# A change to a kernel

A Trainium2 kernel in raw Bass. Each change is traced through the code before it is run; then its result is given, and at the end why.

## The inputs

The reference program's inputs, by name, type and shape:

~~~text
x: float32 [32, 128, 128]
ctx_1024: float32 [32, 128, 128]
L0_attn_ddlerp_w: float32 [128, 128]
L0_attn_mix_r: float32 [128]
L0_attn_mix_k: float32 [128]
L0_attn_mix_v: float32 [128]
L0_attn_mix_g: float32 [128]
L0_attn_mix_w: float32 [128]
L0_attn_r_w: float32 [128, 128]
L0_attn_k_w: float32 [128, 128]
L0_attn_v_w: float32 [128, 128]
L0_attn_g_w: float32 [128, 128]
L0_attn_w_w: float32 [128, 128]
L0_attn_out_w: float32 [128, 128]
L0_attn_gn_weight: float32 [128]
L0_attn_gn_bias: float32 [128]
L0_xattn_wq_w: float32 [128, 1024]
L0_xattn_wq_b: float32 [1024]
L0_xattn_wk_w: float32 [128, 1024]
L0_xattn_wk_b: float32 [1024]
L0_xattn_wv_w: float32 [128, 1024]
L0_xattn_wv_b: float32 [1024]
L0_xattn_mk: float32 [1, 128, 1024]
L0_xattn_mv: float32 [1, 128, 1024]
L0_xattn_wo_w: float32 [1024, 128]
L0_xattn_wo_b: float32 [128]
L0_ffn_router_w: float32 [8, 128]
L0_ffn_w1: float32 [8, 512, 128]
L0_ffn_b1: float32 [8, 512]
L0_ffn_w2: float32 [8, 128, 512]
L0_ffn_b2: float32 [8, 128]
L1_attn_mask: int32 [2, 256]
L1_attn_Wq: float32 [128, 128]
L1_attn_Wk: float32 [128, 128]
L1_attn_Wv: float32 [128, 128]
L1_attn_gq: float32 [8]
L1_attn_bq: float32 [8]
L1_attn_gk: float32 [8]
L1_attn_bk: float32 [8]
L1_attn_Wo: float32 [128, 128]
L1_attn_bo: float32 [128]
L1_xattn_W_proj: float32 [128, 128]
L1_xattn_b_proj: float32 [128]
L1_ffn_weight: float32 [128, 128]
L1_ffn_bias: float32 [128]
L1_ffn_delta_w: float32 [128, 4]
L1_ffn_delta_act: float32 [1]
~~~

## The kernel

This version passes the check below. Parts that the changes do not touch are left out, as marked.

~~~python
from contextlib import ExitStack
import concourse.bass as bass
from concourse import mybir
F32 = mybir.dt.float32
BF16 = mybir.dt.bfloat16
U32 = mybir.dt.uint32
I32 = mybir.dt.int32
ALU = mybir.AluOpType
ACT = mybir.ActivationFunctionType
AX = mybir.AxisListType
D = 128
T = 128
SEQS = 32
GS = 4
# ... lines 15 to 17 left out
DH = D // H
DK = 64
# ... lines 20 to 26 left out
NEG = -1e30
EXP_MHALF = 0.6065306597126334
LN2 = 0.6931471805599453
ROUND = 1.5 * 2.0 ** 23
BLK = 32
NB = D // BLK
def bcast(ap, axis, n):
    shape = list(ap.shape)
    shape.insert(axis, n)
    return ap.unsqueeze(axis).to_broadcast(shape)
KEPT_SEMS = ("ld_a", "ld_b", "ld_m")
SEMS = (
    "su_set", "su_dve", "su_act", "su_pe",
    "in_x", "in_ctx", "in_ctxT", "in_ctP", "st_r", "st_v", "rep_r0", "rep_r1", "rep_v0", "rep_v1", "st_out",
    "ln_st", "ln_mv", "ln_ve", "ln_rs",
    "a_xn", "b_xn", "c_xn", "d_xn", "e_xn", "f_xn", "b_xtp", "c_xtp", "d_xtp", "e_xtp",
    "b_xt", "c_xt", "d_xt", "e_xt",
# ... lines 44 to 50 stand in the diff
    "f_xq", "f_tp", "f_t", "f_mm", "f_yb", "f_y",
)
def decoder(nc, d):
    ctx = ExitStack()
    with ctx:
        def sb(name, shape, dt=F32):
            return ctx.enter_context(nc.sbuf_tensor(name, shape, dt))
        S = {n: ctx.enter_context(nc.semaphore(n)) for n in SEMS}
        nums = [s.num for s in S.values()]
        for n in KEPT_SEMS:
            S[n] = ctx.enter_context(nc.semaphore(n))
        assert max(nums) - min(nums) == len(nums) - 1
        all_sems = range(min(nums), max(nums) + 1)
        P = ctx.enter_context(nc.psum_tensor("P", [128, 8, 512], F32))
        ident = sb("ident", [128, 128])
        identb = sb("identb", [128, 128], BF16)
        maskf = sb("maskf", [128, 2, 128])
# ... lines 68 to 70 left out
        mhalf = sb("mhalf", [128, GS])
# ... lines 72 to 83 left out
        wo = sb("wo", [128, 8, 128])
        rw = sb("rw", [128, E])
        w1 = sb("w1", [128, E * FC, 128])
        b1 = sb("b1", [128, E * FC])
        w2 = sb("w2", [128, E * FC, 128])
        b2 = sb("b2", [E, 128])
        wD = sb("wD", [128, 3 * 128])
        wDo = sb("wDo", [128, 128])
        gbqk = sb("gbqk", [128, 4])
        wE = sb("wE", [128, 128])
        bias4 = sb("bias4", [128, 4, 128])
        wf = sb("wf", [128, 128])
        wqT = sb("wqT", [128, 128])
        dlt = sb("dlt", [128, 5])
        sfac = sb("sfac", [128, 5])
        pol = sb("pol", [128, 5])
        xin = sb("xin", [128, GS, 128])
        ctk = sb("ctk", [128, GS, 128])
        ctT = sb("ctT", [128, N])
# ... lines 103 to 112 stand in the diff
        QT, KT, V = big1, big2, big3
        Vt = V[:, :, :].rearrange("p a n -> p (a n)").rearrange("p (b n) -> p b n", b=GS)
        hT = big1[:, :, :].rearrange("p (e c) n -> p e c n", e=2)
        R8, KV = big2, big3
        lerp = sb("lerp", [128, 5, N])
        aw = sb("aw", [128, 8, N])
        kM = aw[:, 0:4, :].rearrange("p a n -> p (a n)").rearrange("p (b h n) -> p b h n", b=2, h=8)
        XS = sb("XS", [128, GS, T + 1])
        vm = sb("vm", [128, GS, 4, 128])
        pr = sb("pr", [128, 3, 1024])
        ptS = sb("ptS", [128, 2, 1024])
        oT = sb("oT", [128, 2, 8, 128])
        nm = sb("nm", [128, 3, 8])
        rs = sb("rs", [128, 3, 8])
        ri = sb("ri", [128, 3, 8])
        hn_m = sb("hn_m", [128, 128])
        hn_v = sb("hn_v", [128, 128])
# ... lines 130 to 146 left out
        xnA = lerp[:, 0, :].rearrange("p (b n) -> p b n", b=GS)
        xTb = lerp[:, 2, :]
        ctP = lerp[:, 4, :]
        xf = lerp[:, 3, :].rearrange("p (b n) -> p b n", b=GS)
# ... lines 151 to 153 left out
        def link(eng, ins):
            dve_steps[0] += 1
            ins.then_inc(S["dve"], 1)
            eng.wait_ge(S["dve"], dve_steps[0])
        def quantise_parts(eng, dst, src, n, factor):
            nb = n * NB
            v = [t[:, 0:n, :].rearrange("p b (k c) -> p (b k) c", c=BLK) for t in (q1, q2, q3)]
            s = src.rearrange("p b (k c) -> p (b k) c", c=BLK)
            o = dst.rearrange("p b (k c) -> p (b k) c", c=BLK)
            am, sc, rc = amax[:, 0:nb], scl[:, 0:nb], rscl[:, 0:nb]
            def scale():
                link(eng, nc.vector.tensor_reduce(am, s, AX.X, ALU.max, apply_absolute_value=True))
                link(eng, nc.vector.tensor_scalar(am, am, 1e-30, None, ALU.max))
                link(eng, nc.vector.tensor_scalar(sc.bitcast(U32), am.bitcast(U32), 0x7F800000, None,
                                                  ALU.bitwise_and))
                if n == 1:
                    link(eng, nc.vector.tensor_tensor(sc, sc, factor, ALU.mult))
# ... lines 171 to 198 stand in the diff
                dve.wait_ge(S["ln_st"], GS * s + b + 1)
                nc.vector.bn_aggr(mvs[:, k, b, :], st[:, k, b, :]).then_inc(S["ln_mv"], 1)
            for b in seqs:
                dve.wait_ge(S["ln_mv"], GS * s + b + 1)
                nc.vector.tensor_scalar(ve[:, k, b:b + 1], mvs[:, k, b, 1:2], LN_EPS, None, ALU.add)\
                  .then_inc(S["ln_ve"], 1)
# ... lines 205 to 214 stand in the diff
                                        ALU.subtract, ALU.mult).then_inc(S[done], 1)
        ALL = range(GS)
        def layer_norm(dve, s, src, dst, done):
            ln_heads(dve, s, ALL, src)
            ln_tails(dve, s, ALL, src, dst, done)
        def inv_sqrt(dve, v, y, t):
            link(dve, nc.vector.tensor_scalar(t.bitcast(I32), v.bitcast(I32), 1, None,
                                              ALU.arith_shift_right))
            link(dve, nc.vector.tensor_scalar(y.bitcast(I32), t.bitcast(I32), -1.0, float(0x5F3759DF),
                                              ALU.mult, ALU.add))
            for _ in range(3):
                link(dve, nc.vector.scalar_tensor_tensor(out=t, in0=y, scalar=-0.5, in1=y,
                                                         op0=ALU.mult, op1=ALU.mult))
                link(dve, nc.vector.tensor_tensor(t, t, v, ALU.mult))
                link(dve, nc.vector.scalar_tensor_tensor(out=y, in0=t, scalar=1.5, in1=y,
                                                         op0=ALU.add, op1=ALU.mult))
        def head_norm(dve, dst, sq, src, g, eps):
# ... lines 232 to 235 left out
            link(dve, nc.vector.tensor_reduce(m3, src, AX.X, ALU.add))
            link(dve, nc.vector.tensor_scalar(m, m, 1.0 / DH, None, ALU.mult))
            link(dve, nc.vector.tensor_tensor(dst, src, bcast(m3, 3, DH), ALU.subtract))
            link(dve, nc.vector.tensor_tensor(sq, dst, dst, ALU.mult))
# ... lines 240 to 242 left out
            return nc.vector.tensor_tensor(dst, dst, bcast(y3, 3, DH), ALU.mult)
        def xn_transposes(pe, stage, bank):
            pe.wait_ge(S[stage + "_xn"], GS)
            for b in range(GS):
                m = nc.tensor.transpose(P[:, bank, b * T:(b + 1) * T], xn[:, b, :], ident[:, :])
            m.then_inc(S[stage + "_xtp"], 1)
        def xn_channel(act, stage, bank, dst):
            act.wait_ge(S[stage + "_xtp"], 1)
            nc.scalar.copy(dst, P[:, bank, :]).then_inc(S[stage + "_xt"], 1)
# ... lines 252 to 257 left out
        def a_tensor_norm(pe):
            pe.wait_ge(S["a_xn"], GS)
            for b in range(GS):
                m = nc.tensor.transpose(a_bank(0)[:, b * T:(b + 1) * T], xnA[:, b, :], ident[:, :])
            m.then_inc(S["a_pe"], 1)
        def a_tensor_dd(pe):
            pe.wait_ge(S["a_read"], 1)
            nc.tensor.matmul(a_bank(1), wA[:, 0, :], XS[:, :, 0:T], start=True, stop=True).then_inc(S["a_pe"], 1)
        def a_tensor_mix(pe, i):
            a_use(pe, 2 + i)
            pe.wait_ge(S["a_lerp"], i + 1)
            nc.tensor.matmul(a_bank(2 + i), wA[:, 1 + i, :], lerp[:, i, :], start=True,
                             stop=True).then_inc(S["a_pe"], 1)
        def a_tensor_g(pe):
            a_use(pe, 6)
            pe.wait_ge(S["a_lerp"], 5)
            for b in range(GS):
                m = nc.tensor.matmul(a_bank(6)[:, b * T:(b + 1) * T], lerp[:, 4, b * T:(b + 1) * T],
                                     wA[:, 5, :], start=True, stop=True)
            m.then_inc(S["a_pe"], 1)
# ... lines 278 to 299 left out
        def a_scalar_norm(act):
            a_got(act, 0)
            nc.scalar.copy(XS[:, :, 1:T + 1], b3(a_bank(0))).then_inc(S["a_read"], 1)
        def a_scalar_dd(act):
            a_got(act, 1)
            nc.scalar.activation(aw[:, 0, :], a_bank(1), ACT.Tanh).then_inc(S["a_read"], 1)
            act.wait_ge(S["a_read"], 2)
            nc.scalar.activation(aw[:, 1, :], aw[:, 0, :], ACT.Tanh, scale=0.5).then_inc(S["a_th"], 1)
        def a_scalar_r(act):
            a_got(act, 2)
            nc.scalar.copy(aw[:, 2, :], a_bank(2)).then_inc(S["a_read"], 1)
        def a_scalar_v(act):
            a_got(act, 3)
            nc.scalar.copy(aw[:, 6, :], a_bank(3)).then_inc(S["a_read"], 1)
        def a_scalar_k(act):
            a_got(act, 4)
            nc.scalar.copy(aw[:, 0, :], a_bank(4)).then_inc(S["a_read"], 1)
        def a_scalar_w(act):
            a_got(act, 5)
            nc.scalar.activation(aw[:, 1, :], a_bank(5), ACT.Tanh, scale=0.5).then_inc(S["a_read"], 1)
        def a_scalar_g(act):
            a_got(act, 6)
            nc.scalar.activation(aw[:, 4, :], a_bank(6), ACT.Tanh, scale=0.5).then_inc(S["a_g"], 1)
            nc.scalar.copy(aw[:, 5, :], a_bank(6)).then_inc(S["a_read"], 1)
        def a_scalar_o(act):
            a_got(act, 7)
            nc.scalar.copy(aw[:, 7, :], a_bank(7)).then_inc(S["a_read"], 1)
        def a_scalar_og(act):
            a_got(act, 8)
            nc.scalar.copy(aw[:, 5, :], a_bank(8)).then_inc(S["a_read"], 1)
        def a_sync(sp, beside_b):
# ... lines 331 to 334 left out
            if beside_b:
                sp.wait_ge(S["b_pv"], B_UNITS)
# ... lines 337 to 353 left out
        def a_vector_factor(dve):
            dve.wait_ge(S["a_th"], 1)
            nc.vector.tensor_scalar(aw[:, 4, :], aw[:, 1, :], -0.5, 0.5, ALU.mult, ALU.add).then_inc(S["a_fac"], 1)
# ... lines 357 to 365 left out
        def a_vector_mix(dve, lo, hi):
            dve.wait_ge(S["a_dif"], 3)
            for i in range(lo, hi):
                nc.vector.scalar_tensor_tensor(out=lerp[:, i, :], in0=aw[:, 3, :], scalar=mix[:, i:i + 1],
                                               in1=aw[:, 4, :], op0=ALU.mult, op1=ALU.add).then_inc(S["a_lerp"], 1)
        def a_vector_decay(dve):
            dve.wait_ge(S["a_read"], 6)
            link(dve, nc.vector.tensor_scalar(aw[:, 1, :], aw[:, 1, :], 0.5 * EXP_MHALF, 0.5 * EXP_MHALF,
                                              ALU.mult, ALU.add))
            nc.vector.memset(b3(aw[:, 1, :])[:, :, 0:1], 0.0).then_inc(S["a_dec"], 1)
            dve.wait_ge(S["a_dec"], 1)
# ... lines 377 to 388 left out
        def a_vector_add(dve, j):
            m = nc.vector.tensor_tensor(aw[:, 3, :], KV[:, 0, :] if j == 1 else aw[:, 3, :], KV[:, j, :], ALU.add)
            if j == DH - 1:
                m.then_inc(S["a_o"], 1)
            else:
                link(dve, m)
        def a_vector_norm(dve):
            dve.wait_ge(S["a_read"], 8)
            o4 = aw[:, 7, :].rearrange("p (b g c) -> p b g c", b=GS, c=DH)
            w4 = aw[:, 2, :].rearrange("p (b g c) -> p b g c", b=GS, c=DH)
            dve.wait_ge(S["st_r"], 16)
            link(dve, head_norm(dve, o4, w4, o4, H, GN_EPS))
            link(dve, nc.vector.tensor_tensor(b3(aw[:, 7, :]), b3(aw[:, 7, :]), bcast(gnw[:, :], 1, GS), ALU.mult))
            link(dve, nc.vector.tensor_tensor(b3(aw[:, 7, :]), b3(aw[:, 7, :]), bcast(gnb[:, :], 1, GS), ALU.add))
            nc.vector.tensor_tensor(aw[:, 4, :], aw[:, 7, :], aw[:, 5, :], ALU.mult).then_inc(S["a_og"], 1)
        def a_vector_out(dve):
            dve.wait_ge(S["a_pe"], 10)
# ... lines 406 to 422 stand in the diff
            for c in range(lo, hi):
                if c >= 6:
                    pe.wait_ge(S["b_q"], c - 1)
                elif c < 4 and beside_c:
                    pe.wait_ge(S["c_acc"], E + c)
                nc.tensor.matmul(P[:, q_bank(c), :], wq[:, c * 128:(c + 1) * 128], xTb, start=True, stop=True)\
                  .then_inc(S["b_qp"], 1)
        def b_tensor_keys(pe, lo, hi):
            for c in range(lo, hi):
                if c >= 2:
                    pe.wait_ge(S["b_k"], c - 1)
                else:
                    pe.wait_ge(S["b_q"], c + 7)
                nc.tensor.matmul(P[:, 6 + c % 2, :], wk[:, c * 128:(c + 1) * 128], ctP, start=True, stop=True)\
                  .then_inc(S["b_kp"], 1)
        VB = {0: 4, 1: 5, 2: 7, 3: 7, 4: 7, 5: 0, 6: 1, 7: 2}
        def b_tensor_values(pe, chunks, before=3):
# ... lines 440 to 446 left out
                  .then_inc(S["b_vp"], 1)
        def b_scalar_keys(act, lo, hi):
            for c in range(lo, hi):
                act.wait_ge(S["b_kp"], c + 1)
                nc.scalar.activation(KT[:, c, :], P[:, 6 + c % 2, :], ACT.Identity, bias=bqk[:, 1, c:c + 1])\
                  .then_inc(S["b_k"], 1)
        def b_scalar_queries(act, lo, hi):
            for c in range(lo, hi):
                act.wait_ge(S["b_qp"], 1 + c)
                nc.scalar.activation(QT[:, c, :], P[:, q_bank(c), :], ACT.Identity, bias=bqs[:, c:c + 1],
                                     scale=DK ** -0.5).then_inc(S["b_q"], 1)
        def b_vector_values(dve, chunks, before=3):
            for c in chunks:
                b, half = c // 2, c % 2
                dve.wait_ge(S["b_vp"], 1 + c if c < 3 else c - 2 + before)
                nc.vector.tensor_tensor(Vt[:, b, half * 512:(half + 1) * 512], P[:, VB[c], :],
                                        bv[:, half * 512:(half + 1) * 512], ALU.add).then_inc(S["b_v"], 1)
# ... lines 464 to 470 stand in the diff
                else:
# ... lines 472 to 480 stand in the diff
                    pe.wait_ge(S["b_exp"], i - 1)
                for cc in range(2):
                    for hh in range(2):
                        bank = P[:, 2 * (i % 2) + hh, :]
                        rows = slice(64 * hh, 64 * hh + 64)
                        q = QT[rows, c0 + cc, b * T:(b + 1) * T]
                        nc.tensor.matmul(bank[:, cc * KEYS:cc * KEYS + T], q, KT[rows, c0 + cc, b * T:(b + 1) * T],
                                         start=True, stop=True)
                        m = nc.tensor.matmul(bank[:, cc * KEYS + T:(cc + 1) * KEYS], q, mkT[rows, c0 + cc, :],
                                             start=True, stop=True)
                m.then_inc(S["b_s"], 1)
            def transposes(i):
                pe.wait_ge(S["b_norm"], i + 1)
                if i == 0:
                    pe.wait_ge(S["b_v"], 3)
                if i >= 1:
                    pe.wait_ge(S["b_pts"], i)
                for h in range(4):
                    for kb in range(2):
                        m = nc.tensor.transpose(P[:, 4 + kb, h * T:(h + 1) * T],
# ... lines 501 to 514 stand in the diff
                        for hh in range(2):
                            head = 2 * (c0 + cc) + hh
                            src = Vt[:, b, head * DK:(head + 1) * DK] if kb == 0 else mv[:, head * DK:(head + 1) * DK]
                            h = 2 * hh + cc
                            m = nc.tensor.matmul(out[64 * hh:64 * hh + 64, cc * T:(cc + 1) * T], src,
                                                 ptS[:, i % 2, (kb * 4 + h) * T:(kb * 4 + h + 1) * T],
# ... lines 521 to 528 stand in the diff
                m.then_inc(S["b_wo"], 1)
            for i in range(B_UNITS + LAG_PV):
                if i < B_UNITS:
                    scores(i)
                u = i - LAG_PV
                if u % 4 == 0 and u >= 4:
                    project(u // 4 - 1)
                if 0 <= i - LAG_PT < B_UNITS:
                    transposes(i - LAG_PT)
                if i >= LAG_PV:
                    values(u)
# ... lines 540 to 562 stand in the diff
                        e = nc.scalar.activation(pr[:, i % 3, h * KEYS:(h + 1) * KEYS],
                                                 P[:, 2 * (i % 2) + h // 2, (h % 2) * KEYS:(h % 2 + 1) * KEYS],
                                                 ACT.Exp, bias=nm[:, i % 3, h:h + 1],
                                                 accum_out=rs[:, i % 3, h:h + 1])
                    e.then_inc(S["b_exp"], 1)
                if i in beside:
                    beside[i]()
        def b_vector(dve, s, prev, nxt):
# ... lines 571 to 585 stand in the diff
                    ln_heads(dve, s["F"], ALL, y)
            beside.update({0: lambda: b_vector_values(dve, (0,)), 1: second_beside})
            nc.vector.tensor_tensor(x[:, :, :], xin[:, :, :], bcast(bias4[:, 0, :], 1, GS), ALU.add)\
              .then_inc(S["b_x"], 1)
            dve.wait_ge(S["b_x"], 1)
            def row_max(i):
                dve.wait_ge(S["b_s"], i + 1)
                if i >= 3:
                    dve.wait_ge(S["b_exp"], i - 2)
                nc.vector.tensor_reduce(nm[:, i % 3, 0:4],
                                        P[:, 2 * (i % 2):2 * (i % 2) + 2, :].rearrange("p a (h k) -> p (a h) k", k=KEYS),
                                        AX.X, ALU.max, negate=True).then_inc(S["b_max"], 1)
            def normalise(i):
                dve.wait_ge(S["b_exp"], i + 1)
                link(dve, nc.vector.reciprocal(ri[:, i % 3, 0:4], rs[:, i % 3, 0:4]))
                for h in range(4):
# ... lines 602 to 642 stand in the diff
                    m = nc.tensor.matmul(P[:, 5, b * E:(b + 1) * E], xT[:, b * T:(b + 1) * T], rw[:, :],
                                         start=True, stop=True)
                m.then_inc(S["c_lg"], 1)
            def up(e):
                for c in range(FC):
                    n = e * FC + c
                    if n >= 4:
                        pe.wait_ge(S["c_h"], n - 3)
                    nc.tensor.matmul(P[:, n % 4, :], w1[:, n, :], xT[:, :], start=True, stop=True)\
                      .then_inc(S["c_w1"], 1)
            def down(e):
                pe.wait_ge(S["c_h"], FC * (e + 1))
                if e >= 2:
                    pe.wait_ge(S["c_acc"], e - 1)
                for b in range(GS):
                    bank = b if e == E - 1 else 4 + e % 2
                    for c in range(FC):
# ... lines 660 to 674 left out
            m.then_inc(S["c_gtp"], 1)
            down(1)
            pe.wait_ge(S["c_gt"], 1)
            for b in range(GS):
                m = nc.tensor.matmul(P[:, 6, b * T:(b + 1) * T], gT[:, b * T:(b + 1) * T], b2[:, :],
                                     start=True, stop=True)
            m.then_inc(S["c_b2"], 1)
            for e in range(3, E):
                up(e)
                if nxt and e == 6:
                    a_tensor_og(pe)
                down(e - 1)
                if nxt and e == 4:
                    a_tensor_o(pe)
                if nxt and e == 6:
                    a_tensor_out(pe)
            if nxt:
# ... lines 692 to 698 stand in the diff
                    act.wait_ge(S["c_w1"], n + 1)
                    if e >= 2:
                        act.wait_ge(S["c_w2"], e - 1)
                    nc.scalar.activation(hT[:, e % 2, c, :], P[:, n % 4, :], ACT.Gelu,
                                         bias=b1[:, n:n + 1]).then_inc(S["c_h"], 1)
            act.wait_ge(S["ld_m"], 16 * len(loads_m))
            hidden(0)
            hidden(1)
            act.wait_ge(S["c_thin"], 1)
            nc.scalar.activation(rank[:, :, :], lg[:, :, :], ACT.Tanh).then_inc(S["c_th"], 1)
            hidden(2)
            act.wait_ge(S["c_gtp"], 1)
            nc.scalar.copy(gT[:, :], P[0:E, 6, :]).then_inc(S["c_gt"], 1)
            for e in range(3, E):
                if nxt and e == 5:
                    if prev:
                        act.wait_ge(S["st_out"], 16)
# ... lines 716 to 721 left out
        def c_vector(dve, s, nxt):
# ... lines 723 to 739 left out
            dve.wait_ge(S["c_xn"], GS)
# ... lines 741 to 781 left out
            if nxt:
                a_vector_out(dve)
                dve.wait_ge(S["a_x"], 1)
                layer_norm(dve, s["B"], xin, xn, "b_xn")
            add(6)
            dve.wait_ge(S["c_acc"], E - 1)
            for b in range(GS):
# ... lines 789 to 793 left out
                ln_heads(dve, s["D"], [b], x)
            if nxt:
                dve.wait_ge(S["b_xtp"], 1)
            ln_tails(dve, s["D"], ALL, x, xn, "d_xn")
        D_UNITS = 2 * GS
        H_UNITS = 2 * D_UNITS
        h_order = [(kind, n) for n in range(2 * GS) for kind in ("pv", "wo")]
        h_ring = {key: k for k, key in enumerate(h_order)}
        h_bank = P[:, 6, 0:T]
        def h_tensor(pe, nxt):
# ... lines 804 to 834 left out
            def values(i):
                e, n, r = i // D_UNITS, i // 2, i % 2
                k0 = h_ring[("pv", n)]
# ... lines 838 to 853 left out
            def project(n):
                pe.wait_ge(S["h_ring"], h_ring[("wo", n)])
                nc.tensor.matmul(h_bank, oT[:, n % 2, 0, :], (wE if n >= GS else wDo)[:, :],
                                 start=True, stop=True).then_inc(S["h_wo"], 1)
            for i in range(H_UNITS + LAG_PV):
                if i < H_UNITS:
                    scores(i)
                u = i - LAG_PV
                if u % 2 == 0 and u >= 2:
                    project(u // 2 - 1)
                if 0 <= i - LAG_PT < H_UNITS:
                    transposes(i - LAG_PT)
                if i >= LAG_PV:
# ... lines 867 to 870 left out
                if i == LAG_PV - 1 and nxt:
# ... lines 872 to 879 left out
        def h_scalar(act):
            for i in range(H_UNITS + LAG_PT):
                if i >= LAG_PT:
                    u = i - LAG_PT
# ... lines 884 to 887 left out
                    nc.scalar.copy(ptS[:, u % 2, 0:banks.shape[1]], banks).then_inc(S["h_pts"], 1)
# ... lines 889 to 898 left out
        def h_vector(dve, s, nxt):
# ... lines 900 to 916 left out
            def read_outputs(n):
# ... lines 918 to 920 left out
                nc.vector.tensor_copy(oT[:, n % 2, 0, :], h_bank).then_inc(S["h_ring"], 1)
            def read_projected(n):
# ... lines 923 to 926 left out
                if n < GS:
                    dve.wait_ge(S["h_ring"], h_ring[("wo", n)] + 1)
                    ln_heads(dve, s["E"], [b], x)
            def normalised(b):
                ln_tails(dve, s["E"], [b], x, xn, "e_xn")
                dve.wait_ge(S["e_xn"], b + 1)
                link(dve, nc.vector.tensor_tensor(x[:, b, :], x[:, b, :], bias4[:, 2, :], ALU.add))
            for i in range(H_UNITS + LAG_PV):
# ... lines 935 to 938 left out
                if LAG_PT <= i < H_UNITS + LAG_PT and i % 2 == 0:
                    copy_transposes(i - LAG_PT)
# ... lines 941 to 944 left out
                if i >= LAG_PV and i % 2 == 0:
# ... lines 946 to 1005 left out
        def d_scalar(act, prev, nxt):
# ... lines 1007 to 1011 left out
            if prev:
# ... lines 1013 to 1019 left out
            nc.scalar.activation(kTd, P[:, 5, :], ACT.Identity, bias=gbqk[:, 3:4], scale=gbqk[:, 2:3])\
              .then_inc(S["d_k"], 1)
            act.wait_ge(S["d_qkp"], 2)
            nc.scalar.activation(qT, P[:, 4, :], ACT.Identity, bias=gbqk[:, 1:2], scale=gbqk[:, 0:1])\
# ... lines 1024 to 1044 left out
        def e_tensor(pe, i, nxt):
            if 6 <= i < 6 + 2 * GS and i % 2 == 0:
# ... lines 1047 to 1052 left out
                nc.tensor.transpose(P[:, 7, b * T:(b + 1) * T], xn[:, b, :], ident[:, :]).then_inc(S["e_xtp"], 1)
        def e_scalar(act, b):
            act.wait_ge(S["e_xtp"], b + 1)
            nc.scalar.activation(xT[:, b * T:(b + 1) * T], P[:, 7, b * T:(b + 1) * T], ACT.Copy,
                                 scale=DH ** -0.5).then_inc(S["e_xt"], 1)
        def f_tensor_transposes(pe):
            pe.wait_ge(S["f_xq"], 1)
            for b in range(GS):
                m = nc.tensor.transpose(P[:, 7, b * T:(b + 1) * T], xf[:, b, :], ident[:, :])
            m.then_inc(S["f_tp"], 1)
        def f_tensor_product(pe):
            pe.wait_ge(S["f_t"], 1)
            for b in range(GS):
                m = nc.tensor.matmul(P[:, 7, b * T:(b + 1) * T], xfT[:, b * T:(b + 1) * T], wqT[:, :],
                                     start=True, stop=True)
            m.then_inc(S["f_mm"], 1)
        def f_scalar(act):
            act.wait_ge(S["f_tp"], 1)
            nc.scalar.copy(xfT, P[:, 7, :]).then_inc(S["f_t"], 1)
        def f_vector_norm(dve, s):
            ln_tails(dve, s["F"], ALL, y, xf, "f_xn")
            dve.wait_ge(S["f_xn"], GS)
# ... lines 1075 to 1077 left out
        def f_vector_out(dve):
            dve.wait_ge(S["f_mm"], 1)
            dve.wait_ge(S["f_yb"], 1)
            nc.vector.tensor_tensor(y, y, P[:, 7, :].rearrange("p (b n) -> p b n", b=GS), ALU.add)\
              .then_inc(S["f_y"], 1)
# ... lines 1083 to 1092 left out
        loads_b = [
            (wk, d["wk"]), (wq, d["wq"]), (wv, d["wv"]), (bv, bcast(d["bv"], 0, 128)),
            (mkT, d["mkT"].rearrange("(c p) m -> p c m", p=128)),
            (mv, d["mv"]), (wo, d["wo"].rearrange("(c p) n -> p c n", p=128)),
# ... lines 1097 to 1103 left out
        def load(eng, loads, sem):
            with nc.allow_non_contiguous_dma(reason="weights, once"):
                for dst, src in loads:
                    eng.dma_start(dst[tuple(slice(None) for _ in dst.shape)], src).then_inc(S[sem], 16)
        with nc.Block() as block:
            @block.sync
            def _(sp):
                sp.dma_start(xin[:, :, :], d["x"][0:GS].rearrange("b t c -> t b c")).then_inc(S["in_x"], 16)
# ... lines 1112 to 1120 left out
            def _(pool):
                ln_pow(pool, 0, ALL)
                a_gpsimd_diff(pool)
                a_gpsimd(pool)
                ln_pow(pool, 1, ALL)
            @block.tensor
            def _(pe):
                pe.wait_ge(S["ld_a"], 16 * len(loads_a))
                a_tensor_norm(pe)
                a_tensor_dd(pe)
                for i in range(4):
                    a_tensor_mix(pe, i)
                a_tensor_g(pe)
                pe.wait_ge(S["su_dve"], 1)
                nc.tensor.transpose(P[:, 5, 0:128], xf[:, 0, :], ident[:, :]).then_inc(S["su_pe"], 1)
# ... lines 1136 to 1146 left out
            def _(act):
                act.wait_ge(S["ld_a"], 16 * len(loads_a))
                nc.scalar.mul(bqs[:, :], bqk[:, 0, :], DK ** -0.5)
                nc.scalar.activation(pol[:, :], dlt[:, :], ACT.Tanh, scale=4.0).then_inc(S["su_act"], 1)
                a_scalar_norm(act)
                a_scalar_dd(act)
                a_scalar_r(act)
                a_scalar_v(act)
                a_scalar_k(act)
                a_scalar_w(act)
                a_scalar_g(act)
                act.wait_ge(S["su_pe"], 1)
                nc.scalar.copy(wqT[:, :], P[:, 5, 0:128])
# ... lines 1160 to 1166 left out
            def _(dve):
                nc.vector.memset(XS[:, :, :], 0.0).then_inc(S["su_set"], 1)
                nc.vector.memset(mhalf[:, :], -0.5).then_inc(S["su_set"], 1)
# ... lines 1170 to 1172 left out
                layer_norm(dve, 0, xin, xnA, "a_xn")
                dve.wait_ge(S["ld_a"], 16 * len(loads_a))
                a_vector_factor(dve)
                a_vector_mix(dve, 0, 5)
                a_vector_decay(dve)
# ... lines 1178 to 1186 left out
                link(dve, nc.vector.memset(sfac[:, :], 1.0))
                for k in range(9, 0, -1):
                    link(dve, nc.vector.scalar_tensor_tensor(out=sfac[:, :], in0=sfac[:, :], scalar=1.0 / k,
                                                             in1=dlt[:, :], op0=ALU.mult, op1=ALU.mult))
                    link(dve, nc.vector.tensor_scalar(sfac[:, :], sfac[:, :], 1.0, None, ALU.add))
                link(dve, nc.vector.tensor_scalar(sfac[:, :], sfac[:, :], 0.25, None, ALU.mult))
                quantise(dve, xf[:, 0:1, :], wf[:, :].unsqueeze(1), 1, sfac[:, 0:4]).then_inc(S["su_dve"], 1)
# ... lines 1194 to 1201 left out
                layer_norm(dve, 1, xin, xn, "b_xn")
# ... lines 1203 to 1205 left out
        def group(g, prev, nxt):
            dve_steps[0] = 0
            s = {n: k for k, n in enumerate(("F" if prev else "") + ("ACBDE" if nxt else "CDE"))}
            with nc.Block() as block:
                @block.sync
                def _(sp):
# ... lines 1212 to 1215 left out
                    if nxt:
                        following = bass.ds(g * GS + GS, GS)
                        sp.wait_ge(S["b_x"], 1)
                        sp.dma_start(xin[:, :, :], d["x"][following].rearrange("b t c -> t b c"))\
                          .then_inc(S["in_x"], 16)
                    if prev:
# ... lines 1222 to 1227 left out
                    if prev:
                        sp.wait_ge(S["st_out"], 16)
                @block.gpsimd
                def _(pool):
                    if prev:
                        ln_pow(pool, s["F"], ALL)
                        f_gpsimd_bias(pool)
                    if nxt:
                        ln_pow(pool, s["A"], ALL)
                        ln_pow(pool, s["C"], [0])
                        a_gpsimd_diff(pool)
                        ln_pow(pool, s["C"], [1, 2, 3])
                    else:
                        ln_pow(pool, s["C"], ALL)
                    if nxt:
                        a_gpsimd(pool)
                        ln_pow(pool, s["B"], ALL)
                    ln_pow(pool, s["D"], ALL)
                    h_gpsimd(pool, s)
                @block.tensor
                def _(pe):
                    b_tensor(pe, prev, nxt)
# ... lines 1250 to 1253 left out
                def _(act):
                    b_scalar(act, prev, nxt)
                    c_scalar(act, prev, nxt)
                    d_scalar(act, prev, nxt)
                    h_scalar(act)
                @block.vector
                def _(dve):
                    b_vector(dve, s, prev, nxt)
# ... lines 1262 to 1270 left out
        with nc.Block() as block:
# ... lines 1272 to 1276 left out
            def _(pool):
                ln_pow(pool, 0, ALL)
                f_gpsimd_bias(pool)
            @block.tensor
            def _(pe):
                f_tensor_transposes(pe)
                f_tensor_product(pe)
            @block.scalar
            def _(act):
                f_scalar(act)
            @block.vector
            def _(dve):
                ln_heads(dve, 0, ALL, y)
                f_vector_norm(dve, {"F": 0})
                quantise(dve, xf, xf, GS, sfac[:, 4:5]).then_inc(S["f_xq"], 1)
                f_vector_out(dve)
def kernel(**inputs):
# ... lines 1294 to 1304 left out
    arrays = {
# ... lines 1306 to 1314 left out
        "mkT": tr(i["L0_xattn_mk"][0]), "mv": i["L0_xattn_mv"][0], "wo": i["L0_xattn_wo_w"],
# ... lines 1316 to 1326 left out
    for name, a in arrays.items():
        a = _np.ascontiguousarray(a)
        feeds["in_" + name] = a
        d[name] = nc.dram_tensor("in_" + name, a.shape, _mybir.dt.from_np(a.dtype), kind="ExternalInput").ap()
    d["out"] = nc.dram_tensor("out", i["x"].shape, F32, kind="ExternalOutput").ap()
    for name in ("scr_r", "scr_v"):
        d[name] = nc.dram_tensor(name, (128, N), F32, kind="Internal").ap()
# ... lines 1334 to 1336 left out
~~~

## The check

Each version is built for the chip and then run in the instruction-level simulator with its race detector on. The run must end, and the outputs must be finite and agree with the reference within bounds. A version can fail by a data race, a semaphore race, a deadlock, NaN or inf, wrong values, a read of memory that it has not written, or a refusal by the build. The simulator fills memory that was never written with NaN and refuses most reads of bytes that still belong to an earlier tile. The race detector takes semaphore waits and drains, with what follows from them, as order. Queue order serves between TensorE's matmuls and transposes, except in the row-tile case below; on another engine it does not order a compute instruction's write after an earlier compute instruction's read, whatever the distance. It also counts as data races, when nothing orders them, two engines on one PSUM bank and 32-partition quadrant, reads included; two matmuls from different row tiles of one tiling mode into one bank and quadrant; and two Pool instructions in which different Q7 cores both read or both write the same 16 partitions, the cores being counted from each operand's start partition. A wait on an engine's compute instruction covers its earlier compute instructions. Most reads of SBUF or PSUM bytes last written under another tensor's name are refused, padding included.

## Change 1, to the kernel above

~~~diff
--- before.py
+++ after.py
@@ -44,7 +44,7 @@
     "dve",
     "a_pe", "a_read", "a_th", "a_fac", "a_dif", "a_g", "a_lerp", "a_dec", "a_kv", "a_scan", "a_o", "a_og", "a_x",
     "b_qp", "b_kp", "b_vp", "b_k", "b_v", "b_q", "b_x",
-    "b_s", "b_max", "b_exp", "b_norm", "b_pt", "b_pts", "b_pv", "b_ring", "b_wo",
+    "b_s", "b_max", "b_exp", "b_norm", "b_pt", "b_pts", "b_pv", "b_ot", "b_wo", "b_add",
     "c_lg", "c_th", "c_thin", "c_gate", "c_gtp", "c_gt", "c_b2", "c_w1", "c_h", "c_w2", "c_acc",
     "d_qkv", "d_sq", "d_qkn", "d_qkp", "d_q", "d_k", "d_vm", "e_vm",
     "h_km0", "h_km", "h_s", "h_max", "h_exp", "h_norm", "h_pt", "h_pts", "h_ptv", "h_pv", "h_ring", "h_wo",
@@ -103,10 +103,10 @@
         x = sb("x", [128, GS, 128])
         xn = sb("xn", [128, GS, 128])
         xT = sb("xT", [128, N])
-        st = sb("st", [128, 2, GS, 6])
-        mvs = sb("mvs", [128, 2, GS, 2])
-        ve = sb("ve", [128, 2, GS])
-        rstd = sb("rstd", [128, 2, GS])
+        st = sb("st", [128, 3, GS, 6])
+        mvs = sb("mvs", [128, 3, GS, 2])
+        ve = sb("ve", [128, 3, GS])
+        rstd = sb("rstd", [128, 3, GS])
         big1 = sb("big1", [128, 8, N])
         big2 = sb("big2", [128, 8, N])
         big3 = sb("big3", [128, 8, N])
@@ -171,28 +171,30 @@
                 else:
                     link(eng, nc.vector.tensor_scalar(sc, sc, factor, None, ALU.mult))
                 link(eng, nc.vector.reciprocal(rc, sc))
+            def scaled():
                 link(eng, nc.vector.tensor_tensor(v[0], s, bcast(rc, 2, BLK), ALU.mult))
-            def spacing():
                 link(eng, nc.vector.tensor_scalar(v[0], v[0], 6.0, -6.0, ALU.min, ALU.max))
                 link(eng, nc.vector.tensor_scalar(v[1].bitcast(U32), v[0].bitcast(U32), 0x7FFFFFFF, None,
                                                   ALU.bitwise_and))
+            def spacing():
                 link(eng, nc.vector.tensor_scalar(v[1], v[1], 1.0, 4.0, ALU.max, ALU.min))
                 link(eng, nc.vector.tensor_scalar(v[1].bitcast(U32), v[1].bitcast(U32), 0x7F800000, None,
                                                   ALU.bitwise_and))
-            def rounding():
                 link(eng, nc.vector.scalar_tensor_tensor(out=v[2], in0=v[1], scalar=0.5 * ROUND, in1=v[0],
                                                          op0=ALU.mult, op1=ALU.add))
+            def rounding():
                 link(eng, nc.vector.scalar_tensor_tensor(out=v[0], in0=v[1], scalar=-0.5 * ROUND, in1=v[2],
                                                          op0=ALU.mult, op1=ALU.add))
                 return nc.vector.tensor_tensor(o, v[0], bcast(sc, 2, BLK), ALU.mult)
-            return scale, spacing, rounding
+            return scale, scaled, spacing, rounding
         def quantise(eng, dst, src, n, factor):
-            scale, spacing, rounding = quantise_parts(eng, dst, src, n, factor)
+            scale, scaled, spacing, rounding = quantise_parts(eng, dst, src, n, factor)
             scale()
+            scaled()
             spacing()
             return rounding()
         def ln_heads(dve, s, seqs, src):
-            k = s % 2
+            k = s % 3
             for b in seqs:
                 nc.vector.bn_stats(st[:, k, b, :], src[:, b, :]).then_inc(S["ln_st"], 1)
             for b in seqs:
@@ -205,10 +207,10 @@
         def ln_pow(pool, s, seqs):
             for b in seqs:
                 pool.wait_ge(S["ln_ve"], GS * s + b + 1)
-                nc.gpsimd.tensor_tensor(rstd[:, s % 2, b:b + 1], ve[:, s % 2, b:b + 1], mhalf[:, b:b + 1], ALU.pow)\
+                nc.gpsimd.tensor_tensor(rstd[:, s % 3, b:b + 1], ve[:, s % 3, b:b + 1], mhalf[:, b:b + 1], ALU.pow)\
                   .then_inc(S["ln_rs"], 1)
         def ln_tails(dve, s, seqs, src, dst, done):
-            k = s % 2
+            k = s % 3
             for b in seqs:
                 dve.wait_ge(S["ln_rs"], GS * s + b + 1)
                 nc.vector.tensor_scalar(dst[:, b, :], src[:, b, :], mvs[:, k, b, 0:1], rstd[:, k, b:b + 1],
@@ -406,17 +408,6 @@
             nc.vector.tensor_tensor(xin[:, :, :], xin[:, :, :], b3(a_bank(9)), ALU.add).then_inc(S["a_x"], 1)
         B_UNITS = 4 * GS
         LAG_PT, LAG_PV = 2, 3
-        def b_ring_order():
-            order = []
-            for i in range(B_UNITS + LAG_PV):
-                if i >= LAG_PV:
-                    u = i - LAG_PV
-                    if u % 4 == 0 and u >= 4:
-                        order.append(("wo", u // 4 - 1))
-                    order.append(("pv", u))
-            order.append(("wo", GS - 1))
-            return {key: n for n, key in enumerate(order)}, order
-        b_ring, b_order = b_ring_order()
         def q_bank(c):
             return c if c < 4 else 6 + c % 2
         def b_tensor_queries(pe, lo, hi, beside_c):
@@ -464,7 +455,7 @@
         def b_tensor(pe, prev, nxt):
             beside = {0: lambda: b_tensor_values(pe, (0,)), 1: lambda: b_tensor_values(pe, (1, 2))}
             if prev:
-                beside.update({6: lambda: f_tensor_transposes(pe), 7: lambda: f_tensor_product(pe)})
+                beside.update({7: lambda: f_tensor_transposes(pe), 8: lambda: f_tensor_product(pe)})
             def a_start():
                 if prev:
                     pe.wait_ge(S["f_y"], 1)
@@ -472,9 +463,8 @@
                     pe.wait_ge(S["b_v"], 3)
                 a_tensor_norm(pe)
             if nxt:
-                beside.update({9: a_start, 10: lambda: a_tensor_dd(pe), 13: lambda: a_tensor_mix(pe, 0),
-                               14: lambda: a_tensor_mix(pe, 1), 15: lambda: a_tensor_mix(pe, 2),
-                               16: lambda: a_tensor_mix(pe, 3), 17: lambda: a_tensor_g(pe)})
+                beside.update({10: a_start, 11: lambda: a_tensor_dd(pe), 13: lambda: a_tensor_mix(pe, 0),
+                               14: lambda: a_tensor_mix(pe, 1), 15: lambda: a_tensor_mix(pe, 2)})
             def scores(i):
                 b, c0 = i // 4, 2 * (i % 4)
                 if i >= 2:
@@ -501,14 +491,13 @@
                                                 pr[:, i % 3, h * KEYS + kb * T:h * KEYS + (kb + 1) * T],
                                                 ident[:, :])
                 m.then_inc(S["b_pt"], 1)
-            def ring(key):
-                n = b_ring[key]
-                if n >= 1:
-                    pe.wait_ge(S["b_ring"], n)
-                return P[:, 6, 0:256]
+            out = P[:, 6, 0:256]
             def values(i):
                 b, c0 = i // 4, 2 * (i % 4)
-                out = ring(("pv", i))
+                if i >= 1:
+                    pe.wait_ge(S["b_ot"], i)
+                if i >= 4 and i % 4 == 0:
+                    pe.wait_ge(S["b_add"], i // 4)
                 pe.wait_ge(S["b_pts"], i + 1)
                 for cc in range(2):
                     for kb in range(2):
@@ -521,8 +510,7 @@
                                                  start=(kb == 0), stop=(kb == 1))
                 m.then_inc(S["b_pv"], 1)
             def project(b):
-                out = ring(("wo", b))
-                pe.wait_ge(S["b_ring"], b_ring[("pv", 4 * b + 3)] + 1)
+                pe.wait_ge(S["b_ot"], 4 * b + 4)
                 for c in range(8):
                     m = nc.tensor.matmul(out[:, 0:128], oT[:, b % 2, c, :], wo[:, c, :],
                                          start=(c == 0), stop=(c == 7))
@@ -540,23 +528,33 @@
                 if i in beside:
                     beside[i]()
             project(GS - 1)
+            if nxt:
+                a_tensor_mix(pe, 3)
+                a_tensor_g(pe)
         def b_scalar(act, prev, nxt):
             beside = {}
             if prev:
-                beside.update({6: lambda: f_scalar(act)})
-            if nxt:
-                beside.update({9: lambda: a_scalar_norm(act), 10: lambda: a_scalar_dd(act),
+                beside.update({7: lambda: f_scalar(act)})
+            if nxt:
+                beside.update({10: lambda: a_scalar_norm(act), 11: lambda: a_scalar_dd(act),
                                13: lambda: a_scalar_r(act), 14: lambda: a_scalar_v(act),
-                               15: lambda: a_scalar_k(act), 16: lambda: a_scalar_w(act),
-                               17: lambda: a_scalar_g(act)})
-            for i in range(B_UNITS + LAG_PT):
-                if i >= LAG_PT:
+                               15: lambda: a_scalar_k(act)})
+            for i in range(B_UNITS + LAG_PV):
+                if LAG_PT <= i < B_UNITS + LAG_PT:
                     u = i - LAG_PT
                     act.wait_ge(S["b_pt"], u + 1)
                     if u >= 2:
                         act.wait_ge(S["b_pv"], u - 1)
                     nc.scalar.copy(ptS[:, u % 2, :], P[:, 4:6, :].rearrange("p a n -> p (a n)"))\
                       .then_inc(S["b_pts"], 1)
+                if i >= LAG_PV:
+                    u = i - LAG_PV
+                    b, c0 = u // 4, 2 * (u % 4)
+                    act.wait_ge(S["b_pv"], u + 1)
+                    if b >= 2:
+                        act.wait_ge(S["b_wo"], b - 1)
+                    nc.scalar.copy(oT[:, b % 2, c0:c0 + 2, :],
+                                   P[:, 6, 0:256].rearrange("p (c q) -> p c q", c=2)).then_inc(S["b_ot"], 1)
                 if i < B_UNITS:
                     act.wait_ge(S["b_max"], i + 1)
                     for h in range(4):
@@ -571,15 +569,21 @@
             def a_first():
                 dve.wait_ge(S["in_x"], 16)
                 ln_heads(dve, s["A"], ALL, xin)
+            def f_last():
+                rounding().then_inc(S["f_xq"], 1)
+                if nxt:
+                    a_first()
             beside = {}
-            scale, spacing, rounding = quantise_parts(dve, xf, xf, GS, sfac[:, 4:5])
+            scale, scaled, spacing, rounding = quantise_parts(dve, xf, xf, GS, sfac[:, 4:5])
             if prev:
-                beside.update({2: lambda: f_vector_norm(dve, s), 3: scale, 4: spacing,
-                               5: lambda: rounding().then_inc(S["f_xq"], 1), 8: lambda: f_vector_out(dve)})
-            if nxt:
-                beside.update({6: a_first, 7: lambda: ln_tails(dve, s["A"], ALL, xin, xnA, "a_xn"),
-                               10: lambda: a_vector_factor(dve), 12: lambda: a_vector_mix(dve, 0, 2), 13: lambda: a_vector_mix(dve, 2, 4),
-                               14: lambda: a_vector_mix(dve, 4, 5), 18: lambda: a_vector_decay(dve)})
+                beside.update({2: lambda: f_vector_norm(dve, s), 3: scale, 4: scaled, 5: spacing,
+                               6: f_last, 9: lambda: f_vector_out(dve)})
+            if nxt:
+                if not prev:
+                    beside.update({6: a_first})
+                beside.update({8: lambda: ln_tails(dve, s["A"], ALL, xin, xnA, "a_xn"),
+                               11: lambda: a_vector_factor(dve), 12: lambda: a_vector_mix(dve, 0, 2),
+                               13: lambda: a_vector_mix(dve, 2, 4), 14: lambda: a_vector_mix(dve, 4, 5)})
             def second_beside():
                 b_vector_values(dve, (1, 2))
                 if prev:
@@ -602,41 +606,26 @@
                     t = pr[:, i % 3, h * KEYS:(h + 1) * KEYS]
                     m = nc.vector.tensor_scalar(t, t, ri[:, i % 3, h:h + 1], None, ALU.mult)
                 m.then_inc(S["b_norm"], 1)
-            def read_ring(key):
-                n = b_ring[key]
-                src = P[:, 6, 0:256]
-                kind, k = key
-                if kind == "pv":
-                    dve.wait_ge(S["b_pv"], k + 1)
-                    b, c0 = k // 4, 2 * (k % 4)
-                    if b >= 2:
-                        dve.wait_ge(S["b_wo"], b - 1)
-                    nc.vector.tensor_copy(oT[:, b % 2, c0:c0 + 2, :],
-                                          src.rearrange("p (c q) -> p c q", c=2)).then_inc(S["b_ring"], 1)
-                else:
-                    dve.wait_ge(S["b_wo"], k + 1)
-                    nc.vector.tensor_tensor(x[:, k, :], x[:, k, :], src[:, 0:128], ALU.add)\
-                      .then_inc(S["b_ring"], 1)
-                    dve.wait_ge(S["b_ring"], n + 1)
-                    ln_heads(dve, s["C"], [k], x)
-                    c_pending.append(k)
-            todo, c_pending = list(b_order), []
+            def add_projected(b):
+                dve.wait_ge(S["b_wo"], b + 1)
+                nc.vector.tensor_tensor(x[:, b, :], x[:, b, :], P[:, 6, 0:128], ALU.add).then_inc(S["b_add"], 1)
+                dve.wait_ge(S["b_add"], b + 1)
+                ln_heads(dve, s["C"], [b], x)
             for i in range(B_UNITS + LAG_PV):
                 if i < B_UNITS:
                     row_max(i)
                 if 1 <= i <= B_UNITS:
                     normalise(i - 1)
-                if c_pending:
-                    ln_tails(dve, s["C"], [c_pending.pop()], x, xn, "c_xn")
-                if i >= LAG_PV:
-                    if todo[0][0] == "wo":
-                        read_ring(todo.pop(0))
-                    read_ring(todo.pop(0))
+                if i >= 8 and i % 4 == 0:
+                    ln_tails(dve, s["C"], [i // 4 - 2], x, xn, "c_xn")
+                if i >= 7 and i % 4 == 3:
+                    add_projected(i // 4 - 1)
                 if i in beside:
                     beside[i]()
-            read_ring(todo.pop(0))
-            assert not todo
-            ln_tails(dve, s["C"], [c_pending.pop()], x, xn, "c_xn")
+            add_projected(GS - 1)
+            ln_tails(dve, s["C"], [GS - 1], x, xn, "c_xn")
+            if nxt:
+                a_vector_decay(dve)
         def c_tensor(pe, nxt):
             def router():
                 for b in range(GS):
@@ -692,7 +681,11 @@
                 xn_transposes(pe, "b", 7)
             down(E - 1)
         def c_scalar(act, prev, nxt):
+            if nxt:
+                a_scalar_w(act)
             xn_channel(act, "c", 4, xT[:, :])
+            if nxt:
+                a_scalar_g(act)
             def hidden(e):
                 for c in range(FC):
                     n = e * FC + c
~~~

### Trace

1. Hunks in order.
 - SEMS: `b_ring` goes; `b_ot` and `b_add` come.
 - `st`, `mvs`, `ve`, `rstd`: 2 slots become 3.
 - `quantise_parts`: three parts become four. `ln_heads`, `ln_pow`, `ln_tails`: `s % 3`.
 - `b_ring_order` removed.
 - `b_tensor`: F at trips 7, 8; A at 10, 11, 13, 14, 15; `values` and `project` wait on `b_ot`/`b_add` for bank 6; mix 3 and g move after `project(GS - 1)`.
 - `b_scalar`: 19 trips; ACT now copies bank 6 to `oT`.
 - `b_vector`: `f_last`, new trips, `add_projected`, tails at 8, 12, 16, decay last.
 - `c_scalar`: `a_scalar_w`, the c channel copy, then `a_scalar_g`.

2. Names and space. The slot growth is 96+32+16+16 = 160 bytes per partition, too small to sum. No printed line still uses `b_ring`, `todo` or `c_pending`. Both new semaphores are entered through SEMS, and the contiguity assert covers them as before.

3. Can bank 6 be overwritten before it is read? PE trips:
 - Trip 3: `values(0)`, no bank wait. Trip 4: `values(1)` waits `b_ot` 1.
 - Trip 7: `project(0)` waits `b_ot` 4, all four ACT copies; then `values(4)` waits `b_ot` 4 and `b_add` 1.
 - Trip 11: `project(1)` waits 8; `values(8)` waits `b_add` 2.
 - Trip 15: `project(2)` waits 12; `values(12)` waits `b_add` 3.
 - End: `project(3)` waits 16.
 
 Each PE write follows the last read by ACT or DVE.

4. Could ACT and DVE read bank 6 together? DVE reads after `b_wo` b+1, and `project(b)` needed ACT's copy 4b+3. ACT's next read needs `b_pv` 4b+5, raised by `values(4b+4)` only after `b_add` b+1. The two reads are separated both ways. For b=3 ACT has no later bank 6 read before the c gate work. The operand shapes also agree: the copy takes [128,2,128] from 256 columns.

5. `oT` is now written by ACT. For b=2, `act.wait_ge(S["b_wo"], b - 1)` asks 1, `project(0)` finished, the reader of slot 0. For b=3 it asks 2. `project` reads after `b_ot` 4b+4. Slots 0 and 1 have no reader earlier in this block.

6. Deadlock, trip 7. ACT's copy for u=4 waits `b_pv` 5; `values(4)` waits `b_add` 1, from DVE trip 7. DVE needs `b_s` 8, which PE raises at the start of its trip 7 after `b_exp` 6; `normalise(6)` needs `b_exp` 7 from ACT trip 6. `project(0)` needs `b_ot` 4, ACT trip 6. `transposes(5)` needs `b_norm` 6, DVE trip 6, and `b_pts` 5, ACT trip 7's first part, which needs `b_pt` 6?

7. Correction on that last point: ACT trip 7 copies u=5, raising `b_pts` 6. `transposes(5)` needs only `b_pts` 5, from ACT trip 6. Then u=5's copy gets `b_pt` 6, and `b_pv` 4 is `values(3)` from PE trip 6. `values(4)` needs `b_pts` 5. There is no cycle. Trip 3 is easier: ACT waits `b_pv` 1, and `values(0)` waits only `b_pts` 1. Trips 17 and 18 copy u=14 and 15 into `oT`, so `b_ot` reaches 16 before `project(3)` passes.

8. Do `pr` and `ptS` keep their protection? `exp(i)` overwrites `pr` slot i%3, last read by `transposes(i-3)`; ACT trip i has already waited `b_pt` i-1, covering `transposes(i-2)`. `ptS` slot u%2 waits `b_pv` u-1, meaning `values(u-2)`. Both hold.

9. F chain: rounding at DVE 6, transposes at PE 7, `f_scalar` at ACT 7, product at PE 8, out at DVE 9, whose `f_mm` needs no DVE event of trip 9. `a_start` at PE 10 waits `f_y`. Bank 7 therefore passes to A only after DVE's read. `lerp[:, 3]`, which is `xf`, is overwritten at DVE 13 after `f_mm`. The storage of `q1` and `xfT` is left out; the first printed A overwrites of `XS`/`aw`, at 10 and later, follow `f_y`.

10. Quantiser split: every internal instruction is linked and only the last is returned, so moving boundaries leaves values and order intact. `f_last` finishes `xf` and then reads `xin`, after `in_x`.

11. Norm numbering with prev and nxt: F0 A1 C2 B3 D4 E5, slots 0 1 2 0 1 2. DVE traces F heads at 1, A heads at 6, C heads 0 at 7, matching the counters `GS * s + b + 1`. B reuses slot 0 after F's `f_xn` wait; F's `ln_rs` waits cover Pool's `ve` reads. D reuses A's slot after many `link` waits, which cover the A tails. Without prev: A0 C1 B2 D3 E4; A heads at 6 through the separate branch. Without nxt: F0 C1 D2 E3. Pool rewrites `rstd` after a later `ln_ve`, which covers older DVE tails.

12. C tails: at 8, 12, 16 indices 0, 1, 2, each one trip after its heads at 7, 11, 15. Index 3 follows the loop. For tail 1 Pool must finish `a_gpsimd_diff`; its body is left out, but its `a_read` 1 comes from ACT 10 and even `a_fac` is raised at DVE 11, before DVE 12.

13. A steps: factor at DVE 11 waits `a_th`, from ACT 11. ACT's `oT` copy there needs `values(8)`, which needs `b_add` 2, raised at DVE 11 before the beside call. So that closes. Mix 0, 1, 2 at PE 13, 14, 15 need `a_lerp` 1, 2, 3, raised at DVE 12 and 13. ACT r, v, k follow at 13, 14, 15.

14. The moved tail: PE does `project(3)`, mix 3 (`a_lerp` 4), then g. `a_use` and `a_bank` are left out; if g needs `a_read` 6, `a_scalar_w` opens `c_scalar` with no wait on g. ACT then awaits `c_xtp`. DVE raises `c_xn` 4 before `a_vector_decay`, so PE can transpose to bank 4, whose last ACT read is covered by `b_pts` 16. Then `a_scalar_g` writes `aw[:, 4]`; PE's g waited `a_lerp` 5, so the mix reads are over. Decay needs `a_read` 6 only, and rewrites `aw[:, 1]` after ACT's w. ACT program order keeps `a_read` at w=6, g=7.

15. Later bank use: the c stage writes 0 to 6; its printed bank 7 uses are B's transposes after the e loop. Bank 6's next writer is the gate transpose, downstream of the router's DVE work, after `add_projected(3)`. `a_sync` waits `b_pv` 16, after which `KT` and `V` have no reader.

16. Weighing: no fault emerges. The riskiest new access is ACT's read of bank 6 beside DVE's add, closed by `pe.wait_ge(S["b_add"], i // 4)` together with `pe.wait_ge(S["b_ot"], 4 * b + 4)`. Some doubt stays with the unprinted `a_use`, `a_bank` and aliases. The forecast is a pass.

Verdict before the run: it passes the check (chance of passing: 86 in 100).

### Result

The version passed the check.

## Why change 1 passed

A near version deadlocked:

~~~text
DeadlockException: Deadlock detected!
simulate(): machine quiescent with 31 timeline(s) still parked — deadlock:
  core 0 I-2082: parked on SemWait { wait: SyncWait { sync_type: semaphore, id: 155, ant_name: Some("b_max"), wait_mode: sem_ge_imm, wait_value: Some(9), wait_reg: None }, receive_overhead_ns: 8 }
  core 0 I-2617: parked on SemWait { wait: SyncWait { sync_type: semaphore, id: 115, ant_name: Some("ln_st"), wait_mode: sem_ge_imm, wait_value: Some(5), wait_reg: None }, receive_overhead_ns: 7 }
[cut]
~~~

From that version to this one (the hunks that bear on the fault; 3 others are left out):

~~~diff
--- before.py
+++ after.py
@@ -570,11 +570,17 @@
                 dve.wait_ge(S["in_x"], 16)
                 ln_heads(dve, s["A"], ALL, xin)
+            def f_last():
+                rounding().then_inc(S["f_xq"], 1)
+                if nxt:
+                    a_first()
             beside = {}
             scale, scaled, spacing, rounding = quantise_parts(dve, xf, xf, GS, sfac[:, 4:5])
             if prev:
                 beside.update({2: lambda: f_vector_norm(dve, s), 3: scale, 4: scaled, 5: spacing,
-                               6: lambda: rounding().then_inc(S["f_xq"], 1), 9: lambda: f_vector_out(dve)})
-            if nxt:
-                beside.update({7: a_first, 8: lambda: ln_tails(dve, s["A"], ALL, xin, xnA, "a_xn"),
+                               6: f_last, 9: lambda: f_vector_out(dve)})
+            if nxt:
+                if not prev:
+                    beside.update({6: a_first})
+                beside.update({8: lambda: ln_tails(dve, s["A"], ALL, xin, xnA, "a_xn"),
                                11: lambda: a_vector_factor(dve), 12: lambda: a_vector_mix(dve, 0, 2),
                                13: lambda: a_vector_mix(dve, 2, 4), 14: lambda: a_vector_mix(dve, 4, 5)})
~~~

The easiest place to break was the order of the LayerNorm heads on the DVE queue. `ln_heads` waits for absolute counts, `dve.wait_ge(S["ln_st"], GS * s + b + 1)`, so the heads must be issued in the order of the numbering in `group`. That numbering puts A before C.

In this version `6: f_last`, or `beside.update({6: a_first})` when `prev` is false, issues A's heads at trip 6. At trip 7 `add_projected(0)` issues C's first head.

The near version had `7: a_first`. In trip 7 `add_projected` stands before `beside[i]()`, so C's head came first. With no `prev`, A is 0 and C is 1. C's head raised `ln_st` to 1 and then waited for 4 + 0 + 1 = 5, while the four A increments stood behind that wait in the same queue. This matches the parked `ln_st` 5. `row_max(7)` had left `b_max` at 8, which matches the other printed wait, `b_max` 9, needed by ACT at trip 8.

The rule comes from the code's counters and the in-order queue; the message confirms it. The third statistics slot changes no count and cannot lift this wait. Three slots with the old order, and two slots with the new one, are not run.

On a chip. No chip run of this version is shown, and a pass in the simulator leaves that open.

The trace in hindsight. The forecast was right. Step 11 decided it: "A heads at 6, C heads 0 at 7, matching the counters". It covers the place where the near version stopped, though step 16 ranks bank 6 as the riskiest access.

Step 6 is false in "`b_pts` 5, ACT trip 7's first part": the copy for u=4 raises `b_pts` to 5 in ACT trip 6. Step 7 puts this right.

Steps 9, 12, 14 and 15 rest partly on left-out lines: the storage of `q1` and `xfT`, the body of `a_gpsimd_diff`, `a_use` and `a_bank`, and the next writer of bank 6. The pass settles these in the simulator only.

To carry over. When work is moved between trips of an in-order queue and its waits use absolute counts from a stage number that the same queue raises, check that the new issue order, including the order inside one trip, still follows that numbering in every variant of the group.
